# A change to a kernel

A Trainium2 kernel in raw Bass. Each change is traced through the code before it is run; then its result is given, and at the end why.

## The inputs

The reference program's inputs, by name, type and shape:

~~~text
x: float32 [2048, 512]
adj: float32 [2048, 2048]
L1_gnn_W: float32 [8, 512, 64]
L1_gnn_a1: float32 [8, 64]
L1_gnn_a2: float32 [8, 64]
L1_gnn_W1: float32 [256, 512]
L1_gnn_b1: float32 [256]
L1_gnn_W2: float32 [128, 256]
L1_gnn_b2: float32 [128]
L1_gnn_W3: float32 [256, 128]
L1_gnn_b3: float32 [256]
L1_gnn_W4: float32 [512, 256]
L1_gnn_b4: float32 [512]
~~~

## The kernel

This version passes the check below. Parts that the changes do not touch are left out, as marked.

~~~python
from contextlib import ExitStack
import concourse.bass as bass
from concourse import mybir
F32 = mybir.dt.float32
F32R = mybir.dt.float32r
U8 = mybir.dt.uint8
ALU = mybir.AluOpType
ACT = mybir.ActivationFunctionType
AX_X = mybir.AxisListType.X
P = 128
N = 2048
F = 512
T = N // P
H = 8
HD = F // H
HE = HD + 1
KC = F // P
G8 = 8
GW = G8 * P
EPS = 1e-5
SLOPE = 0.2
TINY = 1e-30
def refine_rsqrt(v, chain, count, d, root, y, tmp):
    v.reciprocal(y, root).then_inc(chain, 1)
    v.wait_ge(chain, count + 1)
    v.tensor_tensor(tmp, y, y, ALU.mult).then_inc(chain, 1)
    v.wait_ge(chain, count + 2)
    v.tensor_tensor(tmp, tmp, d, ALU.mult).then_inc(chain, 1)
    v.wait_ge(chain, count + 3)
    v.tensor_scalar(tmp, tmp, -0.5, 1.5, ALU.mult, ALU.add).then_inc(chain, 1)
    v.wait_ge(chain, count + 4)
    v.tensor_tensor(y, y, tmp, ALU.mult).then_inc(chain, 1)
    v.wait_ge(chain, count + 5)
def split_product(pe, acc, hi, lo, rhs_hi, rhs_lo, first):
# ... lines 35 to 40 stand in the diff
        def _(g):
            g.memset(ident[:], 0.0).then_inc(zeroed, 1)
            g.wait_ge(zeroed, 1)
            g.affine_select(out=ident[:], in_=ident[:], compare_op=ALU.not_equal, fill=1.0, base=0,
                            pattern=[[-1, P]], channel_multiplier=1)
def smooth_features(nc, bank, G, x, adj, adj_t):
    with ExitStack() as ctx:
        def sb(name, shape, dt=F32):
            return ctx.enter_context(nc.sbuf_tensor(name, shape, dt))
        def sem(name):
            return ctx.enter_context(nc.semaphore(name))
        h = sb("l0_h", [P, T, F])
        sum_a = sb("l0_sum_a", [P, 2, GW])
        sum_b = sb("l0_sum_b", [P, T, GW])
        rows_t = sb("l0_rows_t", [P, 2, N])
        s_hi = sb("l0_s_hi", [P, 2, GW], F32R)
        s_lo = sb("l0_s_lo", [P, 2, GW], F32R)
        x_hi = sb("l0_x_hi", [P, 2, F], F32R)
        x_lo = sb("l0_x_lo", [P, 2, F], F32R)
        stats = sb("l0_stats", [P, T, 6])
        mv = sb("l0_mv", [P, T, 2])
        var = sb("l0_var", [P, T])
        root = sb("l0_root", [P, T])
        rstd = sb("l0_rstd", [P, T])
        nmr = sb("l0_nmr", [P, T])
        tmp = sb("l0_tmp", [P, T])
# ... lines 67 to 74 left out
        x_loaded = sem("l0_x_loaded")
        rows_loaded = [sem(f"l0_rows_loaded{b}") for b in range(2)]
        ln_chain = sem("l0_ln_chain")
        var_ready = sem("l0_var_ready")
        ln_root = sem("l0_ln_root")
        norm_ready = sem("l0_norm_ready")
        h_ready = sem("l0_h_ready")
# ... lines 82 to 85 left out
        hi_ready = sem("l0_hi_ready")
        lo_ready = sem("l0_lo_ready")
        x_chain = sem("l0_x_chain")
        x_ready = sem("l0_x_ready")
        slot_free = sem("l0_slot_free")
        acc_done = sem("l0_acc_done")
# ... lines 92 to 94 left out
        with nc.Block() as block:
            @block.sync
            def _(sp):
                sp.dma_start(h[:], x.rearrange("(t p) f -> p t f", p=P)).then_inc(x_loaded, 16)
                def load(i, b):
                    rows = bass.ds(i * P, P)
                    sp.dma_start(rows_t[:, b, :], adj_t[rows, :]).then_inc(rows_loaded[b], 16)
                    sp.dma_start(sum_a[:, b, :], adj[rows, 0:GW]).then_inc(rows_loaded[b], 16)
                    sp.dma_start(sum_b[:, i, :], adj[rows, GW:N]).then_inc(rows_loaded[b], 16)
                load(0, 0)
                load(1, 1)
                with sp.Fori(1, T // 2) as j:
                    for b in range(2):
                        sp.wait_ge(summed, 4 * j + 2 * b - 2)
                        sp.wait_ge(lo_ready, 2 * j + b - 1)
                        load(2 * j + b, b)
# ... lines 111 to 180 left out
            def _(a):
# ... lines 182 to 194 left out
                with a.Fori(0, T // 2) as j:
                    for b in range(2):
                        i = 2 * j + b
                        a.wait_ge(slot_free, T + i + 1)
                        a.activation(s_hi[:, b, :], sum_b[:, i, :], ACT.Copy).then_inc(hi_ready, 1)
            @block.gpsimd
            def _(g):
                with g.Fori(0, T // 2) as j:
                    for b in range(2):
                        g.wait_ge(hi_ready, 2 * j + b + 1)
                        g.tensor_tensor(s_lo[:, b, :], sum_a[:, b, :], s_hi[:, b, :].bitcast(F32),
                                        ALU.subtract).then_inc(lo_ready, 1)
                with g.Fori(0, T // 2) as j:
                    for b in range(2):
                        g.wait_ge(hi_ready, T + 2 * j + b + 1)
                        g.tensor_tensor(s_lo[:, b, :], sum_b[:, 2 * j + b, :], s_hi[:, b, :].bitcast(F32),
                                        ALU.subtract).then_inc(lo_ready, 1)
            @block.tensor
            def _(pe):
                pe.sem_inc(slot_free, 2)
                def products(s, b, g, first, last):
                    pe.wait_ge(lo_ready, s + 1)
                    pe.wait_ge(x_ready, s + 1)
                    for k in range(G8):
                        if first and g == 1:
                            pe.wait_ge(g_done, k + 1)
                        cols = slice(k * P, (k + 1) * P)
                        mm = split_product(pe, bank[k][:], s_hi[:, b, cols], s_lo[:, b, cols],
                                           x_hi[:, b, :], x_lo[:, b, :], first)
                        if last:
                            mm.then_inc(acc_done, 1)
                    if not last:
                        mm.then_inc(slot_free, 1)
                for g in range(2):
                    products(T * g, 0, g, True, False)
                    with pe.Fori(0, T // 2 - 1) as j:
                        products(T * g + 2 * j + 1, 1, g, False, False)
                        products(T * g + 2 * j + 2, 0, g, False, False)
                    products(T * g + T - 1, 1, g, False, True)
# ... lines 234 to 240 stand in the diff
        def sem(name):
            return ctx.enter_context(nc.semaphore(name))
        rows = sb("l1_rows", [P, 4, GW])
        a_hi = sb("l1_a_hi", [P, 2, GW], F32R)
        a_lo = sb("l1_a_lo", [P, 2, GW], F32R)
        g_hi = sb("l1_g_hi", [P, 2, F], F32R)
        g_lo = sb("l1_g_lo", [P, 2, F], F32R)
        stats = sb("l1_stats", [P, T, 6])
        mv = sb("l1_mv", [P, T, 2])
# ... lines 250 to 255 stand in the diff
        lo_ready = sem("l1_lo_ready")
        g_chain = sem("l1_g_chain")
        g_ready = sem("l1_g_ready")
        mask_done = sem("l1_mask_done")
# ... lines 260 to 268 stand in the diff
                def load(g, i, r):
                    sp.dma_start(rows[:, r, :], adj_t[bass.ds(i * P, P), g * GW:(g + 1) * GW]
                                 ).then_inc(rows_loaded[r], 16)
# ... lines 272 to 340 stand in the diff
                def products(s, b, g, first, last):
                    pe.wait_ge(g_ready, s + 1)
                    pe.wait_ge(lo_ready, s + 1)
                    for k in range(G8):
                        if first and g == 1:
                            pe.wait_ge(x1_done, k + 1)
                        cols = slice(k * P, (k + 1) * P)
                        mm = split_product(pe, bank[k][:], a_hi[:, b, cols], a_lo[:, b, cols],
                                           g_hi[:, b, :], g_lo[:, b, :], first)
                        if last:
                            mm.then_inc(acc_done, 1)
                    if not last:
                        mm.then_inc(slot_free, 1)
                for g in range(2):
                    products(T * g, 0, g, True, False)
                    with pe.Fori(0, T // 2 - 1) as j:
                        products(T * g + 2 * j + 1, 1, g, False, False)
                        products(T * g + 2 * j + 2, 0, g, False, False)
                    products(T * g + T - 1, 1, g, False, True)
# ... lines 360 to 497 stand in the diff
                    if t % 4 == 3:
                        mm.then_inc(e_turned, 1)
def edge_factors(nc, bank, wh, e, mask, fac, neg_d, md, dst_top):
    with ExitStack() as ctx:
        def sb(name, shape, dt=F32):
            return ctx.enter_context(nc.sbuf_tensor(name, shape, dt))
        def sem(name):
            return ctx.enter_context(nc.semaphore(name))
        GT = 4
        NG = T // GT
        HW = H // 2 * HE
        top = sb("l3_top", [P, 1, H])
        t1 = sb("l3_t1", [P, T, H])
        t2 = sb("l3_t2", [P, T, H])
        t3 = sb("l3_t3", [P, T, H])
        cw = sb("l3_cw", [P, 2, H, HE])
        cw_hi = sb("l3_cw_hi", [P, 2, 2, HW], F32R)
        cw_lo = sb("l3_cw_lo", [P, 2, 2, HW], F32R)
        m_r = sb("l3_mask_r", [P, 2, GT * P], F32R)
        loaded = sem("l3_loaded")
# ... lines 518 to 524 left out
        slot_free = sem("l3_slot_free")
        acc_done = sem("l3_acc_done")
        md_done = sem("l3_md_done")
        with nc.Block() as block:
            @block.sync
            def _(sp):
                sp.dma_start(top[:, 0, :], dst_top.rearrange("h o -> o h").to_broadcast([P, H])
                             ).then_inc(loaded, 16)
# ... lines 533 to 614 left out
def attend(nc, bank, wh, mask, fac, neg_d, md, src_rows):
    with ExitStack() as ctx:
        def sb(name, shape, dt=F32):
            return ctx.enter_context(nc.sbuf_tensor(name, shape, dt))
        def sem(name):
            return ctx.enter_context(nc.semaphore(name))
        PW = 2 * HE
# ... lines 622 to 634 left out
        acc_done = sem("l4_acc_done")
# ... lines 636 to 648 left out
        def of_head(ap, h, tiles=slice(0, T), cols=slice(0, HE)):
            return ap[:, tiles, bass.ds(h, 1), cols].rearrange("p t o e -> p t (o e)")
        with nc.Block() as block:
            @block.sync
            def _(sp):
                def load(h, b):
                    sp.dma_start(src[:, b, :], src_rows[bass.ds(h, 1), :].to_broadcast([P, N])
                                 ).then_inc(src_loaded[b], 16)
                load(0, 0)
                load(1, 1)
                with sp.Fori(1, H // 2) as hp:
                    for hb in range(2):
                        sp.wait_ge(q_ready, 4 * T * hp + 2 * T * (hb - 1))
                        load(2 * hp + hb, hb)
# ... lines 663 to 691 left out
                def cut_hi(h, slot):
                    for n in range(2):
                        a.wait_ge(whole_ready, 2 * h + n + 1)
                        a.activation(parts[:, slot, :, n * HE:(n + 1) * HE], whole[:], ACT.Copy
                                     ).then_inc(part_hi, 1)
# ... lines 697 to 712 left out
                def cut(h, slot):
                    for n, f in enumerate(("A", "C")):
                        p.wait_ge(part_lo, 2 * h + n + 1)
                        p.tensor_tensor(whole[:], of_head(wh, h),
                                        fac[f][:, :, bass.ds(h, 1)].to_broadcast([P, T, HE]),
                                        ALU.mult).then_inc(whole_ready, 1)
                        p.wait_ge(part_hi, 2 * h + n + 1)
                        p.tensor_tensor(parts[:, slot, :, PW + n * HE:PW + (n + 1) * HE], whole[:],
                                        parts[:, slot, :, n * HE:(n + 1) * HE].bitcast(F32),
                                        ALU.subtract).then_inc(part_lo, 1)
# ... lines 723 to 749 left out
            def _(pe):
                pe.sem_inc(acc_done, EARLY)
                with pe.Fori(0, H // 2) as hp:
                    for slot in range(2):
                        h = 2 * hp + slot
                        for half in range(2):
                            n = 2 * h + half
                            for quad in range(NQ):
                                pe.wait_ge(part_lo, 2 * h + 3)
                                pe.wait_ge(q_ready, T * n + QUAD * quad + QUAD)
                                for t in range(G8):
                                    if quad == 0:
                                        pe.wait_ge(acc_free, G8 * n + t + 1)
# ... lines 763 to 768 left out
                                    mm.then_inc(acc_done, 1)
def feed_forward(nc, bank, wh, ident, x1_store, w1_t, b1, w2_t, b2, w3_t, b3, w4_t, b4, out):
    F1, F2, F3 = w1_t.shape[1], w2_t.shape[1], w3_t.shape[1]
    K1, K3 = F1 // P, F3 // P
    TC = 4
    CW = TC * P
    with ExitStack() as ctx:
        def sb(name, shape, dt=F32):
            return ctx.enter_context(nc.sbuf_tensor(name, shape, dt))
        def sem(name):
            return ctx.enter_context(nc.semaphore(name))
        w1_s = sb("l5_w1", [P, KC, F1])
        w2_s = sb("l5_w2", [P, K1, F2])
        w3_s = sb("l5_w3", [P, F3])
        w4_s = sb("l5_w4", [P, K3, F])
        b1_s = sb("l5_b1", [P, K1])
        b2_s = sb("l5_b2", [P, 1])
        b3_s = sb("l5_b3", [P, K3])
# ... lines 787 to 797 stand in the diff
        exp_ready = sem("l5_exp_ready")
        pos_ready = sem("l5_pos_ready")
        enc_ready = sem("l5_enc_ready")
        turned = sem("l5_turned")
        enc_t_ready = sem("l5_enc_t_ready")
        sums_done = sem("l5_sums_done")
        act_ready = sem("l5_act_ready")
        biased = sem("l5_biased")
        rows_done = sem("l5_rows_done")
# ... lines 807 to 900 stand in the diff
    src_rows = nc.dram_tensor("src_rows", (H, N), F32, kind="Internal").ap()
    dst_top = nc.dram_tensor("dst_top", (H, 1), F32, kind="Internal").ap()
    x1_store = nc.dram_tensor("x1_store", (N, F), F32, kind="Internal").ap()
    with ExitStack() as ctx:
        def sb(name, shape, dt=F32, within=ctx):
            return within.enter_context(nc.sbuf_tensor(name, shape, dt))
# ... lines 907 to 914 stand in the diff
        smooth_features(nc, bank, G, x, adj, adj_t)
# ... lines 916 to 924 stand in the diff
        edge_factors(nc, bank, wh, e, mask, fac, neg_d, md, dst_top)
        attend(nc, bank, wh, mask, fac, neg_d, md, src_rows)
        feed_forward(nc, bank, wh, ident, x1_store, w1_t, b1, w2_t, b2, w3_t, b3, w4_t, b4, out)
_WEIGHTS = ("a1", "a2", "W1", "b1", "W2", "b2", "W3", "b3", "W4", "b4")
def kernel(x, adj, L1_gnn_W, **weights):
    import numpy as np
    import concourse.bacc as bacc
    from concourse.bass_utils import run_bass_kernel_spmd
    nc = bacc.Bacc("TRN2", target_bir_lowering=False, num_devices=1)
    arrays = {"x": x, "adj": adj, "adj_t": np.asarray(adj).T, "w": L1_gnn_W}
    for name in _WEIGHTS:
        a = np.asarray(weights[f"L1_gnn_{name}"])
        if name in ("b1", "b2", "b3"):
            a = a.reshape(-1, P)
        arrays[name] = a.T if a.ndim == 2 and name[0] != "a" else a
    arrays = {name: np.ascontiguousarray(a) for name, a in arrays.items()}
    aps = [nc.dram_tensor(name, a.shape, mybir.dt.from_np(a.dtype), kind="ExternalInput").ap()
# ... lines 942 to 945 left out
~~~

## The check

Each version is built for the chip and then run in the instruction-level simulator with its race detector on. The run must end, and the outputs must be finite and agree with the reference within bounds. A version can fail by a data race, a semaphore race, a deadlock, NaN or inf, wrong values, a read of memory that it has not written, or a refusal by the build. The simulator fills memory that was never written with NaN and refuses most reads of bytes that still belong to an earlier tile.

## Change 1, to the kernel above

~~~diff
--- before.py
+++ after.py
@@ -35,6 +35,20 @@
     pe.matmul(acc, hi, rhs_hi, start=first, stop=False, skip_group_check=True)
     pe.matmul(acc, hi, rhs_lo, start=False, stop=False, skip_group_check=True)
     return pe.matmul(acc, lo, rhs_hi, start=False, stop=True, skip_group_check=True)
+def skewed(eng, count, stages):
+    most = max(lag for _, lag in stages)
+    def turn(k, parity):
+        for work, lag in stages:
+            if not isinstance(k, int) or 0 <= k - lag < count:
+                work(k - lag, (parity + lag) % 2)
+    for k in range(most):
+        turn(k, k % 2)
+    pairs = (count - most) // 2
+    with eng.Fori(0, pairs) as j:
+        for b in range(2):
+            turn(2 * j + most + b, (most + b) % 2)
+    for k in range(most + 2 * pairs, count + most):
+        turn(k, k % 2)
 def make_identity(nc, ident):
     with nc.semaphore("ident_zeroed") as zeroed, nc.Block() as block:
         @block.gpsimd
@@ -234,7 +248,7 @@
                     if g == 0:
                         pe.wait_ge(acc_done, G8)
                         pe.sem_inc(slot_free, 1)
-def spread_features(nc, bank, G, x1, mask, rstd, nmr, x, adj_t):
+def spread_and_project(nc, bank, G, x1, mask, wh, e, ident, x, adj_t, w, a1, a2, src_rows, dst_top, x1_store):
     with ExitStack() as ctx:
         def sb(name, shape, dt=F32):
             return ctx.enter_context(nc.sbuf_tensor(name, shape, dt))
@@ -250,6 +264,8 @@
         var = sb("l1_var", [P, T])
         root = sb("l1_root", [P, T])
         tmp = sb("l1_tmp", [P, T])
+        rstd = sb("l1_rstd", [P, T])
+        nmr = sb("l1_nmr", [P, T])
         x_loaded = sem("l1_x_loaded")
         rows_loaded = [sem(f"l1_rows_loaded{b}") for b in range(4)]
         hi_ready = sem("l1_hi_ready")
@@ -260,9 +276,39 @@
         slot_free = sem("l1_slot_free")
         acc_done = sem("l1_acc_done")
         x1_done = sem("l1_x1_done")
-        ln_chain = sem("l1_ln_chain")
+        stats_done = sem("l1_stats_done")
+        mv_done = sem("l1_mv_done")
         var_ready = sem("l1_var_ready")
         ln_root = sem("l1_ln_root")
+        ln_chain = sem("l1_ln_chain")
+        norm_ready = sem("l1_norm_ready")
+        w_f = sb("l2_w", [P, KC, H, HD])
+        w_hi = sb("l2_w_hi", [P, KC, F], F32R)
+        w_lo = sb("l2_w_lo", [P, KC, F], F32R)
+        a_b = sb("l2_a", [P, 2, F])
+        e_t = rows[0:2 * H, 0:2, :].rearrange("p b n -> p (b n)")
+        h2 = rows[:, 2, :].rearrange("p (b f) -> p b f", b=2)
+        prod = sb("l2_prod", [P, 2, 2, F])
+        top = sb("l2_top", [2 * H, 1])
+        w_loaded = sem("l2_w_loaded")
+        w_chain = sem("l2_w_chain")
+        w_ready = sem("l2_w_ready")
+        h_ready = sem("l2_h_ready")
+        turned = sem("l2_turned")
+        t_hi_ready = sem("l2_t_hi_ready")
+        t_lo_ready = sem("l2_t_lo_ready")
+        wh_summed = sem("l2_wh_summed")
+        wh_ready = sem("l2_wh_ready")
+        prod_ready = sem("l2_prod_ready")
+        e_ready = sem("l2_e_ready")
+        e_turned = sem("l2_e_turned")
+        e_copied = sem("l2_e_copied")
+        top_ready = sem("l2_top_ready")
+        stored = sem("l2_stored")
+        top_stored = sem("l2_top_stored")
+        x1_stored = sem("l2_x1_stored")
+        def per_head(ap):
+            return ap.rearrange("p (h d) -> p h d", h=H)
         with nc.Block() as block:
             @block.sync
             def _(sp):
@@ -272,69 +318,138 @@
                 for r in range(4):
                     load(0, r, r)
                 sp.dma_start(x1[:], x.rearrange("(t p) f -> p t f", p=P)).then_inc(x_loaded, 16)
+                for k in range(KC):
+                    sp.dma_start(w_f[:, k, :, :], w[:, k * P:(k + 1) * P, :].rearrange("h p d -> p h d")
+                                 ).then_inc(w_loaded, 16)
+                for n, a in enumerate((a1, a2)):
+                    row = a.rearrange("h d -> (h d)").rearrange("(o f) -> o f", o=1)
+                    sp.dma_start(a_b[:, n, :], row.to_broadcast([P, F])).then_inc(w_loaded, 16)
                 for g in range(2):
                     with sp.Fori(1 - g, T // 4) as j:
                         for r in range(4):
                             sp.wait_ge(lo_ready, T * g + 4 * j + r - 3)
                             sp.wait_ge(mask_done, T * g + 4 * j + r - 3)
                             load(g, 4 * j + r, r)
-            def steps(eng, body):
-                for g in range(2):
-                    with eng.Fori(0, T // 4) as j:
-                        for r in range(4):
-                            body(g, 4 * j + r, r, T * g + 4 * j + r, 4 * g + j)
+                sp.wait_ge(x1_done, T)
+                sp.dma_start(x1_store.rearrange("(t p) f -> p t f", p=P), x1[:]).then_inc(x1_stored, 16)
+                sp.wait_ge(e_copied, 4)
+                sp.dma_start(src_rows, e_t[0:H, :]).then_inc(stored, 16)
+                sp.wait_ge(top_ready, 1)
+                sp.dma_start(dst_top, top[H:2 * H, :]).then_inc(top_stored, 16)
+                sp.wait_ge(stored, 16)
+                sp.wait_ge(top_stored, 16)
+                sp.wait_ge(x1_stored, 16)
             @block.scalar
             def _(a):
-                def cut_hi(g, i, r, s, turn):
-                    a.wait_ge(rows_loaded[r], 16 * turn + 16)
-                    a.wait_ge(slot_free, s + 1)
-                    a.activation(a_hi[:, r % 2, :], rows[:, r, :], ACT.Copy).then_inc(hi_ready, 1)
-                steps(a, cut_hi)
-                a.wait_ge(var_ready, 1)
-                a.activation(root[:], var[:], ACT.Sqrt).then_inc(ln_root, 1)
+                def cut_hi(g):
+                    with a.Fori(0, T // 4) as j:
+                        for r in range(4):
+                            a.wait_ge(rows_loaded[r], 16 * (4 * g + j) + 16)
+                            a.wait_ge(slot_free, T * g + 4 * j + r + 1)
+                            a.activation(a_hi[:, r % 2, :], rows[:, r, :], ACT.Copy).then_inc(hi_ready, 1)
+                def roots(g):
+                    half = slice(G8 * g, G8 * (g + 1))
+                    a.wait_ge(var_ready, g + 1)
+                    a.activation(root[:, half], var[:, half], ACT.Sqrt).then_inc(ln_root, 1)
+                cut_hi(0)
+                cut_hi(1)
+                roots(0)
+                roots(1)
+                def cut_turned(t, b):
+                    a.wait_ge(turned, t + 3)
+                    a.wait_ge(wh_summed, t + 1)
+                    a.activation(g_hi[:, b, :], bank[b][:], ACT.Copy).then_inc(t_hi_ready, 1)
+                def normalise(t, b):
+                    a.wait_ge(turned, t + 1)
+                    a.activation(h2[:, b, :], x1[:, t, :], ACT.Relu, bias=nmr[:, bass.ds(t, 1)],
+                                 scale=rstd[:, bass.ds(t, 1)]).then_inc(h_ready, 1)
+                def take_wh(t, b):
+                    a.wait_ge(wh_summed, t + 3)
+                    a.activation(wh[:, t, :, 0:HD], per_head(bank[2 + b][:]), ACT.Copy).then_inc(wh_ready, 1)
+                a.sem_inc(wh_ready, 2)
+                a.wait_ge(norm_ready, 2)
+                a.wait_ge(mask_done, 2 * T)
+                skewed(a, T, ((normalise, 0), (cut_turned, 1), (take_wh, 2)))
+            @block.gpsimd
+            def _(p):
+                p.sem_inc(prod_ready, 1)
+                def products(t, b):
+                    p.wait_ge(wh_ready, t + 3)
+                    p.wait_ge(e_ready, 2 * t + 2)
+                    for n in range(2):
+                        p.tensor_tensor(per_head(prod[:, b, n, :]), wh[:, t, :, 0:HD], per_head(a_b[:, n, :]),
+                                        ALU.mult).then_inc(prod_ready, 1)
+                skewed(p, T, ((products, 0),))
             @block.vector
             def _(v):
-                def cut(g, i, r, s, turn):
-                    b = r % 2
-                    v.wait_ge(slot_free, s + 1)
-                    v.tensor_copy(g_hi[:, b, :], G[:, i, :]).then_inc(g_chain, 1)
-                    v.wait_ge(g_chain, s + 1)
-                    v.tensor_tensor(g_lo[:, b, :], G[:, i, :], g_hi[:, b, :].bitcast(F32),
-                                    ALU.subtract).then_inc(g_ready, 1)
-                    v.wait_ge(hi_ready, s + 1)
-                    v.tensor_tensor(a_lo[:, b, :], rows[:, r, :], a_hi[:, b, :].bitcast(F32),
-                                    ALU.subtract).then_inc(lo_ready, 1)
-                    v.tensor_scalar(mask[:, i, g * GW:(g + 1) * GW], rows[:, r, :], 0.0, None,
-                                    ALU.is_gt).then_inc(mask_done, 1)
+                v.memset(wh[:, :, :, HD:HE], 1.0)
+                def cut(g):
+                    with v.Fori(0, T // 4) as j:
+                        for r in range(4):
+                            i, s, b = 4 * j + r, T * g + 4 * j + r, r % 2
+                            v.wait_ge(slot_free, s + 1)
+                            v.tensor_copy(g_hi[:, b, :], G[:, i, :]).then_inc(g_chain, 1)
+                            v.wait_ge(g_chain, s + 1)
+                            v.tensor_tensor(g_lo[:, b, :], G[:, i, :], g_hi[:, b, :].bitcast(F32),
+                                            ALU.subtract).then_inc(g_ready, 1)
+                            v.wait_ge(hi_ready, s + 1)
+                            v.tensor_tensor(a_lo[:, b, :], rows[:, r, :], a_hi[:, b, :].bitcast(F32),
+                                            ALU.subtract).then_inc(lo_ready, 1)
+                            v.tensor_scalar(mask[:, i, g * GW:(g + 1) * GW], rows[:, r, :], 0.0, None,
+                                            ALU.is_gt).then_inc(mask_done, 1)
                 def add_y(g):
                     for k in range(G8):
                         n = G8 * g + k
                         v.wait_ge(acc_done, n + 1)
                         v.tensor_tensor(x1[:, n, :], bank[k][:], x1[:, n, :], ALU.add).then_inc(x1_done, 1)
-                def stats_of(g):
-                    v.wait_ge(x1_done, G8 * (g + 1))
-                    with v.Fori(0, G8) as k:
-                        v.bn_stats(stats[:, G8 * g + k, :], x1[:, G8 * g + k, :]).then_inc(ln_chain, 1)
-                with v.Fori(0, T // 4) as j:
-                    for r in range(4):
-                        cut(0, 4 * j + r, r, 4 * j + r, j)
+                def variances(g):
+                    tiles = range(G8 * g, G8 * (g + 1))
+                    half = slice(G8 * g, G8 * (g + 1))
+                    for t in tiles:
+                        v.wait_ge(x1_done, t + 1)
+                        v.bn_stats(stats[:, t, :], x1[:, t, :]).then_inc(stats_done, 1)
+                    for t in tiles:
+                        v.wait_ge(stats_done, t + 1)
+                        v.bn_aggr(mv[:, t, :], stats[:, t, :]).then_inc(mv_done, 1)
+                    v.wait_ge(mv_done, G8 * (g + 1))
+                    v.tensor_scalar(var[:, half], mv[:, half, 1], EPS, None, ALU.add).then_inc(var_ready, 1)
+                def norms(g):
+                    half = slice(G8 * g, G8 * (g + 1))
+                    v.wait_ge(ln_root, g + 1)
+                    refine_rsqrt(v, ln_chain, 5 * g, var[:, half], root[:, half], rstd[:, half], tmp[:, half])
+                    v.scalar_tensor_tensor(out=nmr[:, half], in0=mv[:, half, 0], scalar=-1.0,
+                                           in1=rstd[:, half], op0=ALU.mult, op1=ALU.mult
+                                           ).then_inc(norm_ready, 1)
+                cut(0)
                 v.wait_ge(x_loaded, 16)
                 add_y(0)
-                with v.Fori(0, T // 4) as j:
-                    for r in range(4):
-                        cut(1, 4 * j + r, r, T + 4 * j + r, 4 + j)
-                stats_of(0)
+                cut(1)
+                variances(0)
+                v.wait_ge(w_loaded, 16 * (KC + 2))
+                w_rows = w_f[:].rearrange("p k h d -> p k (h d)")
+                v.tensor_copy(w_hi[:], w_rows).then_inc(w_chain, 1)
+                v.wait_ge(w_chain, 1)
+                v.tensor_tensor(w_lo[:], w_rows, w_hi[:].bitcast(F32), ALU.subtract).then_inc(w_ready, 1)
+                norms(0)
                 add_y(1)
-                stats_of(1)
-                v.wait_ge(ln_chain, T)
-                for t in range(T):
-                    v.bn_aggr(mv[:, t, :], stats[:, t, :]).then_inc(ln_chain, 1)
-                v.wait_ge(ln_chain, 2 * T)
-                v.tensor_scalar(var[:], mv[:, :, 1], EPS, None, ALU.add).then_inc(var_ready, 1)
-                v.wait_ge(ln_root, 1)
-                refine_rsqrt(v, ln_chain, 2 * T, var[:], root[:], rstd[:], tmp[:])
-                v.scalar_tensor_tensor(out=nmr[:], in0=mv[:, :, 0], scalar=-1.0, in1=rstd[:],
-                                       op0=ALU.mult, op1=ALU.mult)
+                variances(1)
+                norms(1)
+                def cut_turned(t, b):
+                    v.wait_ge(t_hi_ready, t + 1)
+                    v.tensor_tensor(g_lo[:, b, :], bank[b][:], g_hi[:, b, :].bitcast(F32),
+                                    ALU.subtract).then_inc(t_lo_ready, 1)
+                def reduce_e(t, b):
+                    for n in range(2):
+                        v.wait_ge(prod_ready, 2 * t + n + 2)
+                        v.tensor_reduce(e[:, t, n * H:(n + 1) * H], per_head(prod[:, b, n, :]),
+                                        AX_X, ALU.add).then_inc(e_ready, 1)
+                v.sem_inc(e_ready, 4)
+                skewed(v, T, ((cut_turned, 0), (reduce_e, 2)))
+                for q in range(4):
+                    v.wait_ge(e_turned, q + 1)
+                    v.tensor_copy(e_t[:, q * 512:(q + 1) * 512], bank[4 + q][0:2 * H, :]).then_inc(e_copied, 1)
+                v.wait_ge(e_copied, 4)
+                v.tensor_reduce(top[:], e_t, AX_X, ALU.max).then_inc(top_ready, 1)
             @block.tensor
             def _(pe):
                 pe.sem_inc(slot_free, 2)
@@ -360,138 +475,25 @@
                     if g == 0:
                         pe.wait_ge(acc_done, G8)
                         pe.sem_inc(slot_free, 1)
-def project_heads(nc, bank, x1, rstd, nmr, wh, e, ident, w, a1, a2, src_rows, dst_range, x1_store):
-    with ExitStack() as ctx:
-        def sb(name, shape, dt=F32):
-            return ctx.enter_context(nc.sbuf_tensor(name, shape, dt))
-        def sem(name):
-            return ctx.enter_context(nc.semaphore(name))
-        w_f = sb("l2_w", [P, KC, H, HD])
-        w_hi = sb("l2_w_hi", [P, KC, F], F32R)
-        w_lo = sb("l2_w_lo", [P, KC, F], F32R)
-        a_b = sb("l2_a", [P, 2, F])
-        h2 = sb("l2_h", [P, 2, F])
-        ht_hi = sb("l2_ht_hi", [P, 2, F], F32R)
-        ht_lo = sb("l2_ht_lo", [P, 2, F], F32R)
-        prod = sb("l2_prod", [P, 2, 2, F])
-        e_t = sb("l2_e_t", [2 * H, N])
-        top = sb("l2_top", [2 * H, 1])
-        loaded = sem("l2_loaded")
-        w_chain = sem("l2_w_chain")
-        w_ready = sem("l2_w_ready")
-        ones_ready = sem("l2_ones_ready")
-        h_ready = sem("l2_h_ready")
-        turned = sem("l2_turned")
-        hi_ready = sem("l2_hi_ready")
-        lo_ready = sem("l2_lo_ready")
-        acc_done = sem("l2_acc_done")
-        wh_ready = sem("l2_wh_ready")
-        prod_ready = sem("l2_prod_ready")
-        e_ready = sem("l2_e_ready")
-        e_turned = sem("l2_e_turned")
-        e_copied = sem("l2_e_copied")
-        top_ready = sem("l2_top_ready")
-        stored = sem("l2_stored")
-        top_stored = sem("l2_top_stored")
-        x1_stored = sem("l2_x1_stored")
-        with nc.Block() as block:
-            @block.sync
-            def _(sp):
-                sp.dma_start(x1_store.rearrange("(t p) f -> p t f", p=P), x1[:]).then_inc(x1_stored, 16)
-                for k in range(KC):
-                    sp.dma_start(w_f[:, k, :, :], w[:, k * P:(k + 1) * P, :].rearrange("h p d -> p h d")
-                                 ).then_inc(loaded, 16)
-                for n, a in enumerate((a1, a2)):
-                    row = a.rearrange("h d -> (h d)").rearrange("(o f) -> o f", o=1)
-                    sp.dma_start(a_b[:, n, :], row.to_broadcast([P, F])).then_inc(loaded, 16)
-                sp.wait_ge(e_copied, 4)
-                sp.dma_start(src_rows, e_t[0:H, :]).then_inc(stored, 16)
-                sp.wait_ge(top_ready, 1)
-                sp.dma_start(dst_range, top[H:2 * H, :]).then_inc(top_stored, 16)
-                sp.wait_ge(stored, 16)
-                sp.wait_ge(top_stored, 16)
-                sp.wait_ge(x1_stored, 16)
-            @block.scalar
-            def _(a):
-                def normalise(t, b):
-                    a.wait_ge(turned, t + 1)
-                    a.activation(h2[:, b, :], x1[:, t, :], ACT.Relu, bias=nmr[:, bass.ds(t, 1)],
-                                 scale=rstd[:, bass.ds(t, 1)]).then_inc(h_ready, 1)
-                def tile(t, b, last):
-                    a.wait_ge(turned, t + 3)
-                    a.wait_ge(acc_done, t + 1)
-                    a.activation(ht_hi[:, b, :], bank[b][:], ACT.Copy).then_inc(hi_ready, 1)
-                    if not last:
-                        normalise(t + 1, 1 - b)
-                    a.wait_ge(acc_done, t + 3)
-                    a.activation(wh[:, t, :, 0:HD], bank[2 + b][:].rearrange("p (h d) -> p h d", h=H),
-                                 ACT.Copy).then_inc(wh_ready, 1)
-                a.sem_inc(wh_ready, 2)
-                normalise(0, 0)
-                with a.Fori(0, T // 2 - 1) as j:
-                    for b in range(2):
-                        tile(2 * j + b, b, False)
-                tile(T - 2, 0, False)
-                tile(T - 1, 1, True)
-            @block.vector
-            def _(v):
-                v.memset(wh[:, :, :, HD:HE], 1.0).then_inc(ones_ready, 1)
-                v.wait_ge(loaded, 16 * (KC + 2))
-                v.tensor_copy(w_hi[:], w_f[:].rearrange("p k h d -> p k (h d)")).then_inc(w_chain, 1)
-                v.wait_ge(w_chain, 1)
-                v.tensor_tensor(w_lo[:], w_f[:].rearrange("p k h d -> p k (h d)"), w_hi[:].bitcast(F32),
-                                ALU.subtract).then_inc(w_ready, 1)
-                v.sem_inc(e_ready, 4)
-                with v.Fori(0, T // 2) as j:
-                    for b in range(2):
-                        t = 2 * j + b
-                        v.wait_ge(hi_ready, t + 1)
-                        v.tensor_tensor(ht_lo[:, b, :], bank[b][:], ht_hi[:, b, :].bitcast(F32),
-                                        ALU.subtract).then_inc(lo_ready, 1)
-                        v.wait_ge(wh_ready, t + 3)
-                        v.wait_ge(e_ready, 2 * t + 2)
-                        for n in range(2):
-                            v.tensor_tensor(prod[:, b, n, :].rearrange("p (h d) -> p h d", h=H),
-                                            wh[:, t, :, 0:HD],
-                                            a_b[:, n, :].rearrange("p (h d) -> p h d", h=H),
-                                            ALU.mult).then_inc(prod_ready, 1)
-                        for n in range(2):
-                            v.wait_ge(prod_ready, 2 * t + n + 1)
-                            v.tensor_reduce(e[:, t, n * H:(n + 1) * H],
-                                            prod[:, b, n, :].rearrange("p (h d) -> p h d", h=H),
-                                            AX_X, ALU.add).then_inc(e_ready, 1)
-                for q in range(4):
-                    v.wait_ge(e_turned, q + 1)
-                    v.tensor_copy(e_t[:, q * 512:(q + 1) * 512], bank[4 + q][0:2 * H, :]).then_inc(e_copied, 1)
-                v.wait_ge(e_copied, 4)
-                v.tensor_reduce(top[:], e_t[:], AX_X, ALU.max).then_inc(top_ready, 1)
-            @block.tensor
-            def _(pe):
-                pe.sem_inc(turned, 2)
-                pe.sem_inc(acc_done, 2)
-                pe.wait_ge(w_ready, 1)
                 def turn(t, b):
                     pe.wait_ge(h_ready, t + 1)
                     for k in range(KC):
                         cols = slice(k * P, (k + 1) * P)
                         mm = pe.transpose(bank[b][:, cols], h2[:, b, cols], ident[:])
                     mm.then_inc(turned, 1)
-                def tile(t, b, last):
-                    if not last:
-                        turn(t + 1, 1 - b)
-                    pe.wait_ge(lo_ready, t + 1)
+                def project(t, b):
+                    pe.wait_ge(t_lo_ready, t + 1)
                     pe.wait_ge(wh_ready, t + 1)
                     for k in range(KC):
                         cols = slice(k * P, (k + 1) * P)
-                        mm = split_product(pe, bank[2 + b][:], ht_hi[:, b, cols], ht_lo[:, b, cols],
+                        mm = split_product(pe, bank[2 + b][:], g_hi[:, b, cols], g_lo[:, b, cols],
                                            w_hi[:, k, :], w_lo[:, k, :], k == 0)
-                    mm.then_inc(acc_done, 1)
-                turn(0, 0)
-                with pe.Fori(0, T // 2 - 1) as j:
-                    for b in range(2):
-                        tile(2 * j + b, b, False)
-                tile(T - 2, 0, False)
-                tile(T - 1, 1, True)
+                    mm.then_inc(wh_summed, 1)
+                pe.wait_ge(x1_done, T)
+                pe.wait_ge(w_ready, 1)
+                pe.sem_inc(turned, 2)
+                pe.sem_inc(wh_summed, 2)
+                skewed(pe, T, ((turn, 0), (project, 1)))
                 pe.wait_ge(e_ready, 2 * T + 4)
                 for t in range(T):
                     mm = pe.transpose(bank[4 + t // 4][0:2 * H, (t % 4) * P:(t % 4 + 1) * P], e[:, t, :], ident[:])
@@ -787,11 +789,12 @@
         b4_s = sb("l5_b4", [P, 1, F])
         neg = sb("l5_neg", [P, TC * H, HD])
         enc = sb("l5_enc", [P, TC, F])
-        enc_t = sb("l5_enc_t", [P, KC, CW])
+        enc_t = sb("l5_enc_t", [P, 2, KC, CW])
         o1 = sb("l5_o1", [P, K1, CW])
         o2 = sb("l5_o2", [P, CW])
         o3 = sb("l5_o3", [P, K3, CW])
-        res = sb("l5_res", [P, TC, F])
+        res = sb("l5_res", [P, 2, TC, F])
+        ROW_BANKS = (7, 4)
         w_loaded = sem("l5_w_loaded")
         x_loaded = sem("l5_x_loaded")
         neg_ready = sem("l5_neg_ready")
@@ -807,94 +810,131 @@
         out_ready = sem("l5_out_ready")
         stored = sem("l5_stored")
         zs = wh[:].rearrange("p t h e -> p (t h) e")
+        NCH = T // TC
         with nc.Block() as block:
             @block.sync
             def _(sp):
                 for dst, src in ((w1_s, w1_t.rearrange("(k p) f -> p k f", p=P)),
+                                 (b1_s, b1), (b2_s, b2), (b3_s, b3),
                                  (w2_s, w2_t.rearrange("(k p) f -> p k f", p=P)),
-                                 (w3_s, w3_t), (w4_s, w4_t.rearrange("(k p) f -> p k f", p=P)),
-                                 (b1_s, b1), (b2_s, b2), (b3_s, b3)):
+                                 (w3_s, w3_t), (w4_s, w4_t.rearrange("(k p) f -> p k f", p=P))):
                     sp.dma_start(dst[:], src).then_inc(w_loaded, 16)
                 sp.dma_start(b4_s[:, 0, :], b4.rearrange("(o f) -> o f", o=1).to_broadcast([P, F])
                              ).then_inc(w_loaded, 16)
-                sp.sem_inc(stored, 16)
-                with sp.Fori(0, T // TC) as c:
-                    rows = bass.ds(c * CW, CW)
+                def rows(c):
+                    return bass.ds(c * CW, CW)
+                def load(c, b):
                     sp.wait_ge(stored, 16 * c + 16)
-                    sp.dma_start(res[:], x1_store[rows, :].rearrange("(t p) f -> p t f", p=P)
+                    sp.dma_start(res[:, b, :, :], x1_store[rows(c), :].rearrange("(t p) f -> p t f", p=P)
                                  ).then_inc(x_loaded, 16)
-                    sp.wait_ge(out_ready, TC * c + 2 * TC)
-                    sp.dma_start(out[rows, :].rearrange("(t p) f -> p t f", p=P), res[:]).then_inc(stored, 16)
-                sp.wait_ge(stored, 16 * (T // TC + 1))
+                def store(c, b):
+                    sp.wait_ge(out_ready, TC * c + TC + 2)
+                    sp.dma_start(out[rows(c), :].rearrange("(t p) f -> p t f", p=P), res[:, b, :, :]
+                                 ).then_inc(stored, 16)
+                sp.sem_inc(stored, 32)
+                for k in range(NCH + 1):
+                    if k < NCH:
+                        load(k, k % 2)
+                    if k:
+                        store(k - 1, (k - 1) % 2)
+                sp.wait_ge(stored, 16 * NCH + 32)
             @block.vector
             def _(v):
-                v.sem_inc(enc_ready, 1)
-                v.sem_inc(out_ready, TC)
-                v.wait_ge(w_loaded, 16 * 8)
-                with v.Fori(0, T // TC) as c:
-                    z = zs[:, bass.ds(c * TC * H, TC * H), 0:HD]
-                    v.wait_ge(enc_ready, c + 1)
+                enc_z = enc[:].rearrange("p t (h d) -> p (t h) d", h=H)
+                def elu(c):
+                    z = zs[:, c * TC * H:(c + 1) * TC * H, 0:HD]
+                    if c:
+                        v.wait_ge(enc_ready, c)
                     v.tensor_scalar(neg[:], z, 0.0, None, ALU.min).then_inc(neg_ready, 1)
-                    v.wait_ge(turned, KC * c + KC)
-                    enc_z = enc[:].rearrange("p t (h d) -> p (t h) d", h=H)
+                    if c:
+                        v.wait_ge(turned, KC * c)
                     v.tensor_scalar(enc_z, z, 0.0, -1.0, ALU.max, ALU.add).then_inc(pos_ready, 1)
                     v.wait_ge(exp_ready, c + 1)
                     v.wait_ge(pos_ready, c + 1)
                     v.tensor_tensor(enc_z, enc_z, neg[:], ALU.add).then_inc(enc_ready, 1)
-                    for k in range(KC):
-                        v.wait_ge(turned, KC * c + KC + k + 1)
-                        v.tensor_copy(enc_t[:, k, :], bank[k][:]).then_inc(enc_t_ready, 1)
-                    v.wait_ge(x_loaded, 16 * c + 16)
-                    v.tensor_tensor(res[:], res[:], b4_s[:].to_broadcast([P, TC, F]), ALU.add).then_inc(biased, 1)
-                    v.wait_ge(biased, c + 1)
+                def take_turned(c, ks):
+                    for k in ks:
+                        v.wait_ge(turned, KC * c + k + 1)
+                        v.tensor_copy(enc_t[:, c % 2, k, :], bank[k % 2][:]).then_inc(enc_t_ready, 1)
+                def finish(c):
+                    b = c % 2
                     for t in range(TC):
                         v.wait_ge(rows_done, TC * c + t + 1)
-                        v.tensor_tensor(res[:, t, :], bank[t][:], res[:, t, :], ALU.add).then_inc(out_ready, 1)
+                        v.tensor_tensor(res[:, b, t, :], bank[ROW_BANKS[t % 2]][:], res[:, b, t, :], ALU.add
+                                        ).then_inc(out_ready, 1)
+                v.sem_inc(out_ready, 2)
+                elu(0)
+                take_turned(0, range(KC))
+                v.wait_ge(w_loaded, 16 * 8)
+                for c in range(NCH):
+                    if c + 1 < NCH:
+                        elu(c + 1)
+                    v.wait_ge(x_loaded, 16 * c + 16)
+                    v.tensor_tensor(res[:, c % 2, :, :], res[:, c % 2, :, :], b4_s[:].to_broadcast([P, TC, F]),
+                                    ALU.add).then_inc(biased, 1)
+                    v.wait_ge(biased, c + 1)
+                    if c + 1 < NCH:
+                        take_turned(c + 1, range(KC))
+                    finish(c)
             @block.scalar
             def _(a):
-                a.wait_ge(w_loaded, 16 * 8)
-                with a.Fori(0, T // TC) as c:
+                def exp(c):
                     a.wait_ge(neg_ready, c + 1)
                     a.activation(neg[:], neg[:], ACT.Exp).then_inc(exp_ready, 1)
-                    a.wait_ge(sums_done, 5 * c + 2)
+                exp(0)
+                a.wait_ge(w_loaded, 16 * 8)
+                for c in range(NCH):
+                    if c + 1 < NCH:
+                        exp(c + 1)
                     for k in range(K1):
-                        a.activation(o1[:, k, :], bank[4 + k][:], ACT.Relu, bias=b1_s[:, k:k + 1]
+                        a.wait_ge(sums_done, 5 * c + k + 1)
+                        a.activation(o1[:, k, :], bank[2 + k][:], ACT.Relu, bias=b1_s[:, k:k + 1]
                                      ).then_inc(act_ready, 1)
                     a.wait_ge(sums_done, 5 * c + 3)
-                    a.activation(o2[:], bank[6][:], ACT.Relu, bias=b2_s[:, 0:1]).then_inc(act_ready, 1)
-                    a.wait_ge(sums_done, 5 * c + 5)
+                    a.activation(o2[:], bank[4][:], ACT.Relu, bias=b2_s[:, 0:1]).then_inc(act_ready, 1)
                     for k in range(K3):
-                        a.activation(o3[:, k, :], bank[4 + k][:], ACT.Relu, bias=b3_s[:, k:k + 1]
+                        a.wait_ge(sums_done, 5 * c + 4 + k)
+                        a.activation(o3[:, k, :], bank[5 + k][:], ACT.Relu, bias=b3_s[:, k:k + 1]
                                      ).then_inc(act_ready, 1)
             @block.tensor
             def _(pe):
-                pe.sem_inc(turned, KC)
+                def turn(c, ks):
+                    pe.wait_ge(enc_ready, c + 1)
+                    for k in ks:
+                        if KC * c + k >= 2:
+                            pe.wait_ge(enc_t_ready, KC * c + k - 1)
+                        for t in range(TC):
+                            mm = pe.transpose(bank[k % 2][:, t * P:(t + 1) * P], enc[:, t, k * P:(k + 1) * P],
+                                              ident[:])
+                        mm.then_inc(turned, 1)
+                turn(0, range(KC))
                 pe.wait_ge(w_loaded, 16 * 8)
-                with pe.Fori(0, T // TC) as c:
-                    pe.wait_ge(enc_ready, c + 2)
-                    for k in range(KC):
-                        pe.wait_ge(out_ready, TC * c + k + 1)
-                        for t in range(TC):
-                            mm = pe.transpose(bank[k][:, t * P:(t + 1) * P], enc[:, t, k * P:(k + 1) * P], ident[:])
-                        mm.then_inc(turned, 1)
+                for c in range(NCH):
+                    more = c + 1 < NCH
                     pe.wait_ge(enc_t_ready, KC * c + KC)
                     for m in range(K1):
                         for k in range(KC):
-                            mm = pe.matmul(bank[4 + m][:], w1_s[:, k, m * P:(m + 1) * P], enc_t[:, k, :],
+                            mm = pe.matmul(bank[2 + m][:], w1_s[:, k, m * P:(m + 1) * P], enc_t[:, c % 2, k, :],
                                            start=k == 0, stop=k == KC - 1)
                         mm.then_inc(sums_done, 1)
-                    pe.wait_ge(act_ready, 5 * c + 2)
+                    pe.wait_ge(out_ready, TC * c + 2)
                     for k in range(K1):
-                        mm = pe.matmul(bank[6][:], w2_s[:, k, :], o1[:, k, :], start=k == 0, stop=k == K1 - 1)
+                        pe.wait_ge(act_ready, 5 * c + k + 1)
+                        mm = pe.matmul(bank[4][:], w2_s[:, k, :], o1[:, k, :], start=k == 0, stop=k == K1 - 1)
                     mm.then_inc(sums_done, 1)
+                    if more:
+                        turn(c + 1, range(0, 2))
                     pe.wait_ge(act_ready, 5 * c + 3)
                     for m in range(K3):
-                        pe.matmul(bank[4 + m][:], w3_s[:, m * P:(m + 1) * P], o2[:], start=True, stop=True
+                        pe.matmul(bank[5 + m][:], w3_s[:, m * P:(m + 1) * P], o2[:], start=True, stop=True
                                   ).then_inc(sums_done, 1)
+                    if more:
+                        turn(c + 1, range(2, KC))
                     pe.wait_ge(act_ready, 5 * c + 5)
                     for t in range(TC):
+                        pe.wait_ge(out_ready, TC * c + t + 1)
                         for k in range(K3):
-                            mm = pe.matmul(bank[t][:], o3[:, k, t * P:(t + 1) * P], w4_s[:, k, :],
+                            mm = pe.matmul(bank[ROW_BANKS[t % 2]][:], o3[:, k, t * P:(t + 1) * P], w4_s[:, k, :],
                                            start=k == 0, stop=k == K3 - 1)
                         mm.then_inc(rows_done, 1)
 def build(nc, x, adj, adj_t, w, a1, a2, w1_t, b1, w2_t, b2, w3_t, b3, w4_t, b4, out):
@@ -907,8 +947,6 @@
         bank = [ctx.enter_context(nc.psum_tensor(f"bank{k}", [P, 512], F32)) for k in range(8)]
         ident = sb("ident", [P, P])
         make_identity(nc, ident)
-        rstd = sb("rstd", [P, T])
-        nmr = sb("nmr", [P, T])
         e = sb("e", [P, T, 2 * H])
         smooth = ctx.enter_context(ExitStack())
         G = smooth.enter_context(nc.sbuf_tensor("G", [P, T, F], F32, side="right"))
@@ -916,9 +954,9 @@
         mask = sb("mask", [P, T, N], U8)
         wh = sb("wh", [P, T, H, HE])
         with nc.sbuf_tensor("x1", [P, T, F], F32) as x1:
-            spread_features(nc, bank, G, x1, mask, rstd, nmr, x, adj_t)
+            spread_and_project(nc, bank, G, x1, mask, wh, e, ident, x, adj_t, w, a1, a2, src_rows, dst_top,
+                               x1_store)
             smooth.close()
-            project_heads(nc, bank, x1, rstd, nmr, wh, e, ident, w, a1, a2, src_rows, dst_top, x1_store)
         fac = {f: sb(f"fac_{f}", [P, T, H]) for f in "ABCD"}
         neg_d = sb("neg_d", [P, T, H])
         md = sb("md", [P, T, H, HE])
~~~

### Trace

1. The hunks, in order.
 - `skewed` is added: a software-pipelining helper.
 - `spread_and_project` absorbs `project_heads`. `rstd`, `nmr`, `stats_done`, `mv_done` and `norm_ready` become local. `w_f`, `w_hi`, `w_lo`, `a_b`, `prod` and `top` join the block. `e_t` and `h2` become views of `rows`, and `g_hi`/`g_lo` replace `ht_hi`/`ht_lo`.
 - Sync gains the weight loads and the stores.
 - ScalarE, VectorE, TensorE and now GpSimd run layer 2 through `skewed` on banks 0-3, with banks 4-7 for `e`.
 - `feed_forward`: `enc_t` and `res` get two slots, banks are reassigned, loops are unrolled, and sync prefetches `res`.
 - `build` drops the outer `rstd` and `nmr`.

2. Space, in bytes per partition.
 - Outer: `ident` 512, `e` 1024, `G` 32768, `mask` 32768, `wh` 33280, `x1` 32768, making 133120.
 - Layer 1: `rows` 16384, `a_hi`/`a_lo` 16384, `g_hi`/`g_lo` 8192, making 174080. `stats`, `mv` and five small tiles add 832, giving 174912.
 - Layer 2: `w_f`, `w_hi` and `w_lo` 24576, `a_b` 4096, `prod` 8192, giving 211776, plus `top` at 4.
 - The Trainium skill's SBUF page gives 224 KiB less 16 KiB of scratch, so 212992. About 1.2 KiB remains, so it fits unless the builder holds more than that.

3. `skewed` by hand.
 - TensorE has most=1 and pairs=7. k=0 gives turn(0), the loop covers k=1..14, k=15 gives turn(15) and project(14), and k=16 gives project(15).
 - ScalarE has most=2: the loop covers k=2..15, then 16 and 17 drain.
 - GpSimd has most=0 and eight pairs, with no tail.
 - Parity `(parity + lag) % 2` equals that of k-lag. All tiles appear once.

4. Does the `rows` aliasing collide with layer 1?
 - `h2` is written after `a.wait_ge(mask_done, 2 * T)`, which follows every VectorE read of `rows`. ScalarE's own copies signalled `hi_ready`, which VectorE awaited.
 - `e_t` occupies slots 0-1 and `h2` slot 2, so they are disjoint. Every load was awaited through `rows_loaded`.
 - `g_hi` is rewritten after `norm_ready` 2, which descends from `acc_done` 16, so TensorE has finished reading it.

5. Layer 2 slots.
 - normalise(t) waits `turned` t+1, seeded with 2, so turn(t-2) is done.
 - On TensorE, turn(2) follows project(0), which awaited `t_lo_ready` 1; both readers of bank 0 are finished by then.
 - project(t) waits `wh_ready` t+1, seeded with 2, so bank 2+b was taken for t-2.
 - ScalarE overwrites `g_hi` slot b after `wh_summed` t+1, so project(t-2) is done.
 - At a middle trip, t=8, these waits are 9, 9 and 9, each meaning tile 6.

6. Does the GpSimd handoff hold?
 - products(0) waits `wh_ready` 3 (2+1) and `e_ready` 2 (seed 4). products(2) waits `e_ready` 6, which is both reductions of tile 0.
 - VectorE waits `prod_ready` 2t+n+2 with seed 1: for t=0 that is 2 then 3, for t=15 it is 32 and 33.
 - Operands are all SBUF, as GpSimd needs. `a_b` is covered transitively: VectorE's `w_loaded` 96, then `w_ready`, TensorE, `wh_summed`, `wh_ready`.

7. Cyclic wait? At step k ScalarE's take_wh(k-2) needs project(k-2), in TensorE's step k-1. That needs VectorE's cut_turned(k-2), which needs ScalarE's step k-1. VectorE's reduce_e(k-4) before it needs take_wh(k-4), in ScalarE's step k-2. Every edge points backwards, so no cycle.

8. Norms. `refine_rsqrt(..., 5 * g, ...)` adds five to `ln_chain`, so counts 0 and 5 match. `bn_aggr` waits `stats_done` t+1, and `var` waits `mv_done` 8 then 16. `ln_root` 1 and 2 come from `roots(0)` and `roots(1)`; `roots(0)` sits after `cut_hi(1)`, while `norms(0)` sits after `cut(1)`, so nothing is held up. `e` ends at `e_ready` 36 = 4 + 32.

9. `feed_forward` banks.
 - Turns alternate banks 0/1. For c=0, k=2, `enc_t_ready` 1 means k=0 was copied.
 - `sums_done` counts 2+1+2 = 5 per chunk, as ScalarE assumes.
 - Bank 4 at w2 waits `out_ready` 4c+2 with seed 2, so row t=3 of chunk c-1 is out. For rows, t=1 follows `act_ready` 5c+5, so ScalarE has read bank 4. For t=2, the wait 4c+3 means row 0 is out of bank 7.
 - `enc_t` slot reuse: take_turned(c+1) waits on turns queued behind chunk c-1's matmuls, and the skill's TensorE page has matmuls complete in program order.
 - `enc` and `neg` are held by `turned` KC*c and `enc_ready` c.

10. Weights: seven loads in the tuple plus `b4` make 8, matching `16 * 8`, and that wait asks for the whole total. Order among them does not matter.

11. Sync's prefetch, with values. `sp.sem_inc(stored, 32)`. k=0: load(0) waits `stored` 16, met. k=1: load(1) waits 32, met at once by the same seed. So load(0) and load(1) are issued back to back, into slots 0 and 1, and both do `.then_inc(x_loaded, 16)` on one semaphore.
 Can VectorE tell them apart? At c=0 it does `v.wait_ge(x_loaded, 16 * c + 16)`, a wait for 16 while up to 32 can arrive. Nothing in sync stands between the two DMAs. The skill's DMA page states that completion is not FIFO per issuing engine, and that two in-flight DMAs sharing one semaphore can meet the first's threshold with the second's increments. The add on `res[:, 0, :, :]` may then read bytes load(0) has not landed.
 Does another edge order them? VectorE's preceding waits are `w_loaded`, `turned`, `exp_ready` and `enc_ready`; none descends from load(0). The removed version issued each load after the previous store, so only one was in flight. The question stays open on every reading of the code.

12. Other prefetch points. load(2) waits `stored` 48 and only store(0) can supply it. load(3) waits 64 from stores 0 and 1. store(2) and store(3) may overlap, but the final wait 96 is their full total. The weak wait is the one for 16 on `x_loaded`, while the other rings (`rows_loaded[b]`, `src_loaded[b]`) keep one semaphore per slot.

13. Weighing. Layers 1 and 2 close, and the space is tight but fits. The one open fault is `x_loaded`: two unordered DMA completions can satisfy a single intermediate wait. It is structural, so a race detector should report it whatever the timing. It might be named as a race on `res`, but the wait itself is the ambiguous object. The forecast is a semaphore race in `feed_forward`.

Verdict before the run: it fails with a semaphore race (chance of passing: 13 in 100).

### Result

The version failed with a semaphore race.

~~~text
SemaphoreRace: DVE (I-4686) waits for semaphore $181 l5_x_loaded >= 16, which can be met by SP (I-4645) (incremented it to 16) and also by SP (I-4647) (incremented it to 32): on hardware the wait may pass after either.
~~~

## Trying a fix

Step 11 found this: SP (I-4645) is load(0), SP (I-4647) is load(1), and DVE (I-4686) waits at c=0 for `l5_x_loaded` >= 16. Each `res` slot needs its own load semaphore, which keeps the prefetch. The `stored` waits count only stores already issued and can stay.

~~~diff
--- before.py
+++ after.py
@@ -797,5 +797,5 @@
         ROW_BANKS = (7, 4)
         w_loaded = sem("l5_w_loaded")
-        x_loaded = sem("l5_x_loaded")
+        x_loaded = [sem(f"l5_x_loaded{b}") for b in range(2)]
         neg_ready = sem("l5_neg_ready")
         exp_ready = sem("l5_exp_ready")
@@ -827,5 +827,5 @@
                     sp.wait_ge(stored, 16 * c + 16)
                     sp.dma_start(res[:, b, :, :], x1_store[rows(c), :].rearrange("(t p) f -> p t f", p=P)
-                                 ).then_inc(x_loaded, 16)
+                                 ).then_inc(x_loaded[b], 16)
                 def store(c, b):
                     sp.wait_ge(out_ready, TC * c + TC + 2)
@@ -870,5 +870,5 @@
                     if c + 1 < NCH:
                         elu(c + 1)
-                    v.wait_ge(x_loaded, 16 * c + 16)
+                    v.wait_ge(x_loaded[c % 2], 16 * (c // 2) + 16)
                     v.tensor_tensor(res[:, c % 2, :, :], res[:, c % 2, :, :], b4_s[:].to_broadcast([P, TC, F]),
                                     ALU.add).then_inc(biased, 1)
~~~

Chunks 0 to 3 wait for 16, 16, 32 and 32, each on its slot's semaphore. load(2) follows `stored` 48, so store(0) and VectorE's wait for 16 on slot 0 come before it; load(3) follows 64 in the same way. One more semaphore is used and no tile bytes. The risk left is a second fault that the first message hid, but the bank and slot counts in `feed_forward` recount cleanly. Chance of passing: 90 in 100.

The patched version passed the check.

The run confirms that one load semaphore per `res` slot suffices and that the shared `stored` can stay; it says nothing of a chip, where the patched version was not run. It is a cure: each wait counts every increment its own semaphore can then receive. No ordering wait is added, and the two-slot prefetch stays whole. The price is one semaphore. The printed code shows no other place to mend.

## Why change 1 failed

An intermediate count on one semaphore identifies a DMA only if no later DMA's increments can arrive before the counted ones have landed. The Trainium skill's DMA page gives the reason: completion is not FIFO per issuing engine. Before the change, each load was issued after the previous store had completed, so one load at most was outstanding. On a chip, by that page, the bias add could read bytes of `res[:, 0, :, :]` that have not landed.

The trace in hindsight. The forecast before the run was right, by the real cause. Step 11 decided it, with the right values.

Step 7 is false in "reduce_e(k-4) before it": VectorE runs cut_turned(k-2) before reduce_e(k-4) in its step k-2; the reduction ahead of it is reduce_e(k-5). The edges still point backwards.

Step 11 lists the preceding waits as "`w_loaded`, `turned`, `exp_ready` and `enc_ready`"; `pos_ready` is missing, and it does not descend from load(0) either.

Splitting `x_loaded` by slot mends the wait for 16.

The result settles the `x_loaded` doubt. The pass of the patched version shows that the build accepts the tight layer 1 space and that the check finds no second fault behind the first.

To carry over. When a single-slot DMA load loop becomes a two-slot prefetch, check whether two loads can be in flight on one semaphore while a consumer waits for an intermediate count; seeding the free-slot semaphore for two slots permits exactly that.
